# A change to a kernel

A Trainium2 kernel in raw Bass. Each change is traced through the code before it is run; then its result is given, and at the end why.

## The inputs

From the reference program:

~~~python
kernel_name = 'mk_adaln_d1_jaxref_r4_9c84b6'
~~~

The reference program's inputs, by name, type and shape:

~~~text
L0_attn_X: float32 [4, 512, 512]
L0_attn_W_in: float32 [1536, 512]
L0_attn_b_in: float32 [1536]
L0_attn_W_out: float32 [512, 512]
L0_attn_b_out: float32 [512]
L0_ffn_gate_w: float32 [64, 512]
L0_ffn_gu_w: float32 [64, 256, 512]
L0_ffn_dp_w: float32 [64, 512, 128]
L0_ffn_sh_gate_w: float32 [128, 512]
L0_ffn_sh_up_w: float32 [128, 512]
L0_ffn_sh_down_w: float32 [512, 128]
L0_ffn_sh_gate1_w: float32 [1, 512]
L0_c: float32 [4, 512]
L0_wmod: float32 [512, 3072]
~~~

## The kernel

This version passes the check below. Parts that the changes do not touch are left out, as marked.

~~~python
from contextlib import ExitStack
import numpy as np
import concourse.bass as bass
from concourse import mybir
ALU = mybir.AluOpType
ACT = mybir.ActivationFunctionType
F32 = mybir.dt.float32
BF16 = mybir.dt.bfloat16
I32 = mybir.dt.int32
U32 = mybir.dt.uint32
P = 128
BATCH = 4
SEQ = 512
D = 512
KC = D // P
TPB = SEQ // P
TOKENS = BATCH * SEQ
TILES = TOKENS // P
# ... lines 19 to 22 left out
INNER = 128
EV = EXPERTS + 1
GU = 2 * INNER
# ... lines 26 to 30 left out
EXPERT_TILES = TOKENS * TOPK // P + EXPERTS
# ... lines 32 to 44 left out
NMOD = 6
# ... lines 46 to 53 left out
class Tally:
    def __init__(self, sem, start=0):
        self.sem, self.start, self.n = sem, start, 0
    def mark(self, ins):
        ins.then_inc(self.sem, 1)
        self.n += 1
        return self.start + self.n
def build(nc, x_in, w_in, b_col, b_row, w_out, b_out, gates, experts, c_t, w_mod, tables, rope_rows,
# ... lines 62 to 68 left out
    with ctx:
        def sb(name, shape, dt=F32):
            return ctx.enter_context(nc.sbuf_tensor(name, shape, dt))
        def sem(name):
            return ctx.enter_context(nc.semaphore(name))
# ... lines 74 to 81 left out
        kb, vb, rope_t, res_t = (region[4][:, i * D:(i + 1) * D] for i in range(4))
# ... lines 83 to 97 left out
        xn = sb("xn", [P, TPB, D])
        h2 = sb("h2", [P, TPB, D])
        h2T = sb("h2T", [P, KC, SEQ])
        rows_a = sb("rows_a", [P, 3, D])
# ... lines 102 to 118 left out
        stats = sb("stats", [P, TPB, 6])
        mean_var = sb("mean_var", [P, TILES, 2])
        rstd = sb("rstd", [P, TILES])
        shift = sb("shift", [P, TILES])
        std = sb("std", [P, TILES])
# ... lines 124 to 174 left out
                   ((16, 17, 18), (26, 27, 28)), ((20, 21, 22), (29, 30, 31))]
        back_half = [[(wqkv if h[0] >= 20 else front)[:, (h[0] % 20) * D:(h[0] % 20 + LATE // 2) * D]
                      .rearrange("p (k d) -> p k d", k=LATE // 2) for h in halves] for halves in back_at]
        back = [[half[:, k, :] for half in halves for k in range(LATE // 2)] for halves in back_half]
        early = ([wo[:, i, :] for i in range(4)] + [xn[:, i, :] for i in range(4)] + [h2[:, i, :] for i in range(4)]
                 + [rows_a[:, i, :] for i in range(3)] + [rows_b[:, i, :] for i in range(2)] + [bias_kv[:, i, :] for i in range(2)]
                 + [r[:, 2 * i:2 * i + 2, :].rearrange("p a c -> p (a c)") for r in (kcos, ksin) for i in range(2)]
                 + [qcos[:, :], qsin[:, :], shared_act[:, :], shared_inter[:, :]]
                 + [shared_w[:, i * D:(i + 1) * D] for i in range(3)] + [region[5][:, i * D:(i + 1) * D] for i in (2, 3)])
        early = [early[k * TILES:(k + 1) * TILES] for k in range(EARLY)]
        assert all(len(e) == TILES for e in early)
        modr = [h2[0:BATCH, 0:3, :], h2T[0:BATCH, 0:3, :]]
        bout_r = h2[0:BATCH, 3, :]
        first = [h2T[0:BATCH, 3, :], shared_inter[0:BATCH, :]]
        mod_t = [shared_w[0:BATCH, i * D:(i + 1) * D] for i in range(3)]
# ... lines 190 to 196 stand in the diff
        s_wmod_part = [sem(f"s_wmod0_{k}") for k in range(KC)]
        s_wmod = [sem(f"s_wmod{i}") for i in range(NMOD)]
        s_x0 = sem("s_x0")
        s_x1 = sem("s_x1")
        s_xrest = sem("s_xrest")
        s_win = [sem("s_win_q"), sem("s_win_k"), sem("s_win_v")]
        s_att = sem("s_att")
        s_late = sem("s_late")
        s_modw = sem("s_modw")
        s_rows_a = sem("s_rows_a")
        s_rows_b = sem("s_rows_b")
        s_rows_g = sem("s_rows_g")
        s_prefill = sem("s_prefill")
        s_h2w = sem("s_h2w")
        s_kept = sem("s_kept")
# ... lines 212 to 216 left out
        s_silu = sem("s_silu")
        s_mod = sem("s_mod")
        s_mod_late = sem("s_mod_late")
        s_modv = sem("s_modv")
        s_modT = sem("s_modT")
        s_modr = sem("s_modr")
        s_first = sem("s_first")
        s_cst = sem("s_cst")
        s_v = sem("s_v")
        s_vl = sem("s_vl")
        s_va = sem("s_va")
        s_vb = sem("s_vb")
        s_vq = sem("s_vq")
        s_vc = sem("s_vc")
        s_vd = sem("s_vd")
# ... lines 232 to 237 stand in the diff
        s_kv = sem("s_kv")
        s_kvr = sem("s_kvr")
        s_kro = sem("s_kro")
        s_ksq = sem("s_ksq")
        s_kvp = sem("s_kvp")
        s_rn = sem("s_rn")
        s_q = sem("s_q")
        s_qT = sem("s_qT")
        s_qro = sem("s_qro")
        s_as = sem("s_as")
        s_ar = sem("s_ar")
        s_arow = sem("s_arow")
        s_woa = sem("s_woa")
        s_o = sem("s_o")
        s_or = sem("s_or")
# ... lines 253 to 314 left out
        def x_at(g):
            return x[:, bass.ds(g * D, D)]
# ... lines 317 to 320 left out
        FIRST_TURN = (3, 5, 6, 7)
        LAST = BATCH - 1
        KEPT, HELD = 1, 2
        h2T_of = {0: h2T, KEPT: hT, HELD: h2T, LAST: xn}
# ... lines 325 to 328 left out
        HT = TPB // 2
        def finish_h2(eng, b, tiles=range(TPB)):
            eng.wait_ge(s_rows_b, 32 * (b + 1))
            eng.wait_ge(s_tpC, KC * (b + 1))
            for i in tiles:
                eng.tensor_tensor(h2[:, i, :], h2[:, i, :], rows_b[:, 0, :], ALU.mult).then_inc(s_h2m, 1)
                eng.wait_ge(s_h2m, TPB * b + i + 1)
                eng.tensor_tensor(h2[:, i, :], h2[:, i, :], rows_b[:, 1, :], ALU.add).then_inc(s_h2, 1)
# ... lines 337 to 340 left out
        def _(sp):
            sp.dma_start(cT[:, :], c_t).then_inc(s_cT, 16)
            def load_wmod(m):
                sp.dma_start(wmod[m], w_mod[:, :, m * D:(m + 1) * D]).then_inc(s_wmod[m], 16)
# ... lines 345 to 362 left out
            def load_rows_a(b):
                for m in range(3):
                    sp.dma_start(rows_a[:, m, :], mod_row(m, b)).then_inc(s_rows_a, 16)
# ... lines 366 to 375 left out
            sp.dma_start(x_tiles[:, TPB:2 * TPB, :], x_view[1]).then_inc(s_x1, 16)
# ... lines 377 to 387 left out
            def next_rows_a(b):
                sp.wait_ge(s_woa, KC * b)
                sp.wait_ge(s_res, TPB * b)
# ... lines 391 to 443 left out
            def all_landed(e):
                tiles = sp.value_load(cum_i[0:1, e:e + 1], min_val=e, max_val=EXPERT_TILES)
                for j, landed in enumerate(s_sc):
                    sp.wait_ge(landed, ((tiles + (YBUFS - 1 - j)) >> (YBUFS.bit_length() - 1)) * 16)
# ... lines 448 to 493 left out
        def _(pool):
            pool.iota(tbl[:, :], pattern=[[0, DUMMY_COL + 1]], base=PAIRS, channel_multiplier=0).then_inc(s_fill, 1)
            pool.iota(pair[:, :, :], pattern=[[P * TOPK, TILES], [1, TOPK]], base=0, channel_multiplier=TOPK).then_inc(s_fill, 1)
            pool.iota(first_row[:, :], pattern=[[TOKENS, EXPERTS]], base=0, channel_multiplier=0).then_inc(s_fill, 1)
            def put_pair(b, i, k, done):
                pool.indirect_dma_start(
                    out=slots[:, :], out_offset=bass.IndirectOffsetOnAxis(ap=place[b % 2][:, i, k:k + 1], axis=0),
                    in_=pair[:, b * TPB + i, k:k + 1], in_offset=None).then_inc(done, 16)
            def scatter(b, first, last):
                pool.wait_ge(s_place, b + 1)
                for n in range(first, last):
                    put_pair(b, n // TOPK, n % TOPK, s_scat[b % 2])
            def scatter_picks(i, tiles):
                for k in PICKS[i]:
                    for n in tiles:
# ... lines 509 to 514 stand in the diff
                for n in range(0, TOPK * TPB, TOPK):
                    scatter(b, n, n + TOPK)
                    landed(b, n + TOPK)
            pool.wait_ge(s_place, LAST + 1)
            scatter_picks(0, range(HT))
            pool.wait_ge(s_place, LAST + 2)
            scatter_picks(0, range(HT, TPB))
            scatter_picks(1, range(TPB))
            def gather(t, s):
                if not (isinstance(t, int) and t < ROUND):
                    pool.wait_ge(s_T, t - ROUND + 1)
                    pool.wait_ge(s_wgt, t - ROUND + 1)
                apart(pool)
                pool.indirect_dma_start(
                    out=xg[s], out_offset=None, in_=h2_rows[:, :],
# ... lines 530 to 544 left out
            def first_gathers(tiles):
                for n in tiles:
# ... lines 547 to 570 left out
            for g in range(FIRST_SUMS, TILES):
                pool.tensor_tensor(early[0][g], early[0][g], early[1][g], ALU.add).then_inc(s_pool_sum, 1)
        @block.scalar
        def _(sc):
            sc.wait_ge(s_cT, 16)
            sc.activation(silu_c[:, :], cT[:, :], ACT.Silu).then_inc(s_silu, 1)
            def norm1(b):
                sc.wait_ge(s_mv, b + 1)
                if b:
                    sc.wait_ge(s_tpA, KC * b)
                    sc.wait_ge(s_res, TPB * b)
                for i in range(TPB):
                    sc.activation(xn[:, i, :], x_at(b * TPB + i), ACT.Identity, bias=shift[:, b * TPB + i:b * TPB + i + 1],
                                  scale=rstd[:, b * TPB + i:b * TPB + i + 1]).then_inc(s_xn, 1)
            def turned_h(b, part=range(KC)):
# ... lines 586 to 588 left out
                for c in part:
                    sc.wait_ge(s_tpA, KC * b + c + 1)
                    at = c * BATCH + b
                    sc.activation(hT[:, c, :], bank[c % 2 if b else FIRST_TURN[c]][:, :], ACT.Identity, bias=firstc[:, at:at + 1],
                                  scale=firstc[:, KC * BATCH + at:KC * BATCH + at + 1]).then_inc(s_hT, 1)
            def key_norms(b, tiles=range(TPB)):
                for i in tiles:
# ... lines 596 to 612 left out
            def norm2(b):
# ... lines 614 to 616 left out
                for i in range(TPB):
                    sc.activation(h2[:, i, :], x_at(b * TPB + i), ACT.Identity, bias=shift2[:, i:i + 1],
                                  scale=rstd2[:, i:i + 1]).then_inc(s_xn2, 1)
            def turned_h2(b, part=range(KC)):
                if b == HELD:
                    sc.wait_ge(s_kept, 16)
                elif b:
# ... lines 624 to 631 left out
            def norm2_half(b, j):
# ... lines 633 to 635 left out
                for i in range(HT * j, HT * j + HT):
                    sc.activation(h2[:, i, :], x_at(b * TPB + i), ACT.Identity, bias=shift2[:, i:i + 1],
                                  scale=rstd2[:, i:i + 1]).then_inc(s_xn2, 1)
            def turned_h2_half(b, j):
                sc.wait_ge(s_res, TPB * BATCH)
                for c in range(KC):
                    sc.wait_ge(s_tpC, KC * b + 2 * j + c // 2 + 1)
                    at = c * BATCH + b
                    sc.activation(xn[:, c, HT * P * j:HT * P * (j + 1)],
# ... lines 645 to 714 left out
            def round_act(r):
                for s in range(ROUND):
# ... lines 717 to 719 left out
                    elif s + 1 < ROUND:
# ... lines 721 to 735 left out
        def _(ve):
            def step(t, ins):
                ve.wait_ge(t.sem, t.mark(ins))
            t0 = Tally(s_v)
            ve.memset(ones_bf[:, :], 1.0).then_inc(s_cst, 1)
            ve.memset(ones1[:, :], 1.0).then_inc(s_cst, 1)
            step(t0, ve.memset(heads[:, :], 0.0))
            for i in range(TPB):
                ve.memset(heads[i * QUAD:i * QUAD + 1, :], 1.0).then_inc(s_cst, 1)
            ve.memset(mask[:, :, 0:1], 1.0).then_inc(s_cst, 1)
            ve.memset(seen[:, TPB, :], 0.0).then_inc(s_cst, 1)
            def one_over_root(t, n, to, last, cols=slice(0, TPB)):
                step(t, ve.tensor_scalar(to.bitcast(I32), var[:, n, cols].bitcast(I32), 1, 0x7fffffff,
                                         ALU.logical_shift_right, ALU.bitwise_xor))
                step(t, ve.tensor_scalar(to, to, ROOT_GUESS, None, ALU.mult))
                for i in range(3):
                    step(t, ve.scalar_tensor_tensor(out=corr[:, n, cols], in0=to, scalar=-0.5, in1=to, op0=ALU.mult, op1=ALU.mult))
                    step(t, ve.tensor_tensor(corr[:, n, cols], corr[:, n, cols], var[:, n, cols], ALU.mult))
                    done = ve.scalar_tensor_tensor(out=to, in0=corr[:, n, cols], scalar=1.5, in1=to, op0=ALU.add, op1=ALU.mult)
                    if last is None or i < 2:
# ... lines 756 to 768 stand in the diff
                    c = t.mark(ve.bn_aggr(mean_var[:, b * TPB + i, :], stats[:, i, :]))
                ve.wait_ge(s_vl, c)
                step(t, ve.tensor_scalar(var[:, 0, :], mean_var[:, at, 1], LN_EPS, None, ALU.add))
                one_over_root(t, 0, rstd[:, at], None)
                step(t, ve.tensor_tensor(std[:, at], var[:, 0, :], rstd[:, at], ALU.mult))
                ve.scalar_tensor_tensor(out=shift[:, at], in0=mean_var[:, at, 0], scalar=-1.0, in1=rstd[:, at],
                                        op0=ALU.mult, op1=ALU.mult).then_inc(s_mv, 1)
            def residual(b, tiles=range(TPB)):
                for i in tiles:
                    g = b * TPB + i
                    ve.wait_ge(s_rows_a, 48 * (b + 1))
                    ve.wait_ge(s_xn, g + 1)
                    if g:
# ... lines 782 to 788 stand in the diff
            stats1(0)
            ve.wait_ge(s_const, 16)
            ve.tensor_copy(tri_bf[:, :], const[:, C_TRI:C_TRI + P]).then_inc(s_cst, 1)
            ve.wait_ge(s_mod, 2)
            t0.mark(ve.tensor_copy(first[0], mod_bank[0]))
            step(t0, ve.tensor_scalar(first[1], mod_bank[1], 1.0, None, ALU.add))
            ve.nop().then_inc(s_first, 1)
            ve.wait_ge(s_modT, 1)
            ve.tensor_copy(firstc[:, :], bank[2][:, 0:2 * KC * BATCH]).then_inc(s_modv, 1)
            def away_from_zero(m, to):
                g = mod_bank[m]
                if m >= 3:
                    ve.wait_ge(s_mod_late, 3)
                else:
                    ve.wait_ge(s_mod, m + 1)
                t0.mark(ve.tensor_scalar(mod_t[0], g, 0.0, 2.0, ALU.is_ge, ALU.mult))
                step(t0, ve.tensor_scalar(mod_t[2], g, -1.0, 0.25, ALU.mult, ALU.max))
                step(t0, ve.tensor_tensor(mod_t[1], g, mod_t[2], ALU.max))
                step(t0, ve.tensor_scalar(mod_t[2], mod_t[0], -1.0, None, ALU.add))
                step(t0, ve.tensor_tensor(to, mod_t[2], mod_t[1], ALU.mult))
            away_from_zero(2, modr[0][:, 0, :])
            ve.wait_ge(s_small, 32)
            step(t0, ve.tensor_tensor(mod_t[0], bout_r, first[0], ALU.add))
            t0.mark(ve.tensor_tensor(modr[0][:, 1, :], modr[0][:, 0, :], first[1], ALU.mult))
            step(t0, ve.tensor_tensor(modr[0][:, 2, :], modr[0][:, 0, :], mod_t[0], ALU.mult))
# ... lines 814 to 820 stand in the diff
                    if i or b:
                        ve.wait_ge(s_ksq, TPB * b + i)
                        ve.wait_ge(s_kvp, TPB * b + i)
                    t.mark(ve.tensor_tensor(kb, bank[2][:, :], bias_kv[:, 0, :], ALU.add))
                    ve.wait_ge(s_va, t.start + t.n)
                    ve.nop().then_inc(s_kvr, 1)
                    t.mark(ve.tensor_tensor(rope_t[:, 0:HALF], kb[:, HALF:ROT], ksin[:, i, 0:HALF], ALU.mult))
                    c = t.mark(ve.tensor_tensor(rope_t[:, HALF:ROT], kb[:, 0:HALF], ksin[:, i, HALF:ROT], ALU.mult))
                    ve.wait_ge(s_va, c)
# ... lines 830 to 835 stand in the diff
                    if i == 0 and b:
                        ve.wait_ge(s_as, b)
                    ve.tensor_tensor(kv[:, i, :], kb, vb, ALU.mult).then_inc(s_kvp, 1)
            def key_roots(b):
                t = Tally(s_va, VA * b + 6 * TPB)
                ve.wait_ge(s_ksq, TPB * (b + 1))
                step(t, ve.tensor_scalar(var[:, 2, :], ksq[:, :], 1e-24, None, ALU.max))
                if b:
                    ve.wait_ge(s_rn, b)
                    ve.wait_ge(s_ar, TPB * b)
                one_over_root(t, 2, krn[:, :], s_rn)
                assert t.n == VA - 6 * TPB, t.n
            def rope_queries(b):
                t = Tally(s_vq, VQ * b)
                ve.wait_ge(s_qT, KC * b + 2)
                if b:
                    ve.wait_ge(s_qro, 2 * b)
                t.mark(ve.tensor_tensor(rope_q[0], qT[:, 1, :], qsin[:, :], ALU.mult))
                c = t.mark(ve.tensor_tensor(rope_q[1], qT[:, 0, :], qsin[:, :], ALU.mult))
                ve.wait_ge(s_vq, c)
                t.mark(ve.tensor_tensor(qT[:, 0, :], qT[:, 0, :], qcos[:, :], ALU.mult))
                c = t.mark(ve.tensor_tensor(qT[:, 1, :], qT[:, 1, :], qcos[:, :], ALU.mult))
                ve.wait_ge(s_vq, c)
                ve.tensor_tensor(qT[:, 0, :], qT[:, 0, :], rope_q[0], ALU.subtract).then_inc(s_qro, 1)
                ve.tensor_tensor(qT[:, 1, :], qT[:, 1, :], rope_q[1], ALU.add).then_inc(s_qro, 1)
                assert t.n == VQ - 1, t.n
            def take_sums(b):
                ve.wait_ge(s_ar, TPB * (b + 1))
                if b:
                    ve.wait_ge(s_as, b)
                ve.tensor_copy(arow[:, :], bank[7][:, :]).then_inc(s_arow, 1)
            def weigh_w_out(b):
                t = Tally(s_vq, VQ * b + VQ - 1)
                ve.wait_ge(s_as, b + 1)
                ve.wait_ge(s_rows_a, 48 * (b + 1))
                if b:
                    ve.wait_ge(s_woa, KC * b)
                step(t, ve.tensor_copy(asum[:, :], bank[6][:, 0:KC]))
                if b:
                    ve.wait_ge(s_o, TPB * b)
                for k in range(KC):
                    ve.scalar_tensor_tensor(out=woa[:, k, :], in0=wo[:, k, :], scalar=asum[:, k:k + 1],
                                            in1=rows_a[:, 0, :], op0=ALU.mult, op1=ALU.mult).then_inc(s_woa, 1)
            VD = 5 + TPB
            def spots(b, at, t):
                step(t, ve.tensor_scalar(spot[:, at, :], ktop[:, b * TPB:(b + 1) * TPB, :][:, at, :], -1.0, None, ALU.add))
                t.mark(ve.tensor_scalar(spot_p[:, at, :], spot[:, at, :], P - 1, 10, ALU.bitwise_and, ALU.logical_shift_left))
                step(t, ve.tensor_scalar(spot_c[:, at, :], spot[:, at, :], 7, None, ALU.logical_shift_right))
                ve.tensor_tensor(place[b % 2][:, at, :], spot_c[:, at, :], spot_p[:, at, :], ALU.bitwise_or).then_inc(s_place, 1)
            def places(b):
                t = Tally(s_vd, VD * b)
# ... lines 887 to 893 left out
                ve.scalar_tensor_tensor(out=key[:, :, :], in0=rank_c[:, :, :], scalar=1.0, in1=mask[:, :, 1:EV],
                                        op0=ALU.add, op1=ALU.mult).then_inc(s_key, 1)
                ve.wait_ge(s_key, b + 1)
                for i in range(TPB):
                    c = t.mark(ve.max(ktop[:, b * TPB + i, :], key[:, i, :]))
# ... lines 899 to 903 left out
            def weights(b):
                t = Tally(s_vw, (TPB + 2) * b)
# ... lines 906 to 908 left out
                for i in range(TPB):
                    t.mark(ve.scalar_tensor_tensor(out=wtok[:, i, :], in0=etop[:, i, :], scalar=1.0, in1=mask[:, i, 1:EV],
                                                   op0=ALU.mult, op1=ALU.mult, accum_out=esum[:, i:i + 1]))
                step(t, ve.tensor_scalar(sh1[:, :], esh[:, :], 1.0, None, ALU.add))
                ve.reciprocal(gate_sh[:, b * TPB:(b + 1) * TPB], sh1[:, :]).then_inc(s_gate, 1)
                step(t, ve.reciprocal(rsum[:, :], esum[:, :]))
                ve.tensor_tensor(wtok[:, :, :], wtok[:, :, :], rsum[:, :].unsqueeze(2).to_broadcast([P, TPB, EXPERTS]),
                                 ALU.mult).then_inc(s_wt, 1)
            VB = 3 * TPB + 12
            def add_x(b, i, t=None):
                t = t or Tally(s_vb, VB * b + 3 * i)
# ... lines 920 to 922 left out
                g = x_at(b * TPB + i)
                ve.wait_ge(s_o, TPB * b + i + 1)
                ve.wait_ge(s_res, TPB * b + i + 1)
                step(t, ve.tensor_tensor(g, bank[4 + i % 2][:, :], g, ALU.add))
                ve.nop().then_inc(s_or, 1)
                step(t, ve.bn_stats(stats2[:, i, :], g))
                apart(ve)
                step(t, ve.bn_aggr(mean_var2[:, i, :], stats2[:, i, :]))
            def roots2(b):
                t = Tally(s_vb, VB * b + 3 * TPB)
                step(t, ve.tensor_scalar(var[:, 1, :], mean_var2[:, :, 1], LN_EPS, None, ALU.add))
                one_over_root(t, 1, rstd2[:, :], None)
                ve.scalar_tensor_tensor(out=shift2[:, :], in0=mean_var2[:, :, 0], scalar=-1.0,
                                        in1=rstd2[:, :], op0=ALU.mult, op1=ALU.mult).then_inc(s_mv2, 1)
                assert t.n == VB - 3 * TPB
            def roots2_half(b, j, t):
                at = slice(HT * j, HT * j + HT)
                step(t, ve.tensor_scalar(var[:, 1, at], mean_var2[:, at, 1], LN_EPS, None, ALU.add))
                one_over_root(t, 1, rstd2[:, at], None, at)
                ve.scalar_tensor_tensor(out=shift2[:, at], in0=mean_var2[:, at, 0], scalar=-1.0,
                                        in1=rstd2[:, at], op0=ALU.mult, op1=ALU.mult).then_inc(s_mv2, 1)
            def choose_half(b, j, t):
# ... lines 945 to 953 left out
                for i in range(TPB)[at]:
                    c = t.mark(ve.max(topv[:, i, :], logit[:, i, 1:EV]))
                ve.wait_ge(s_vc, c)
                for i in range(TPB)[at]:
                    c = t.mark(ve.match_replace(replaced[:, i, :], topv[:, i, :], logit[:, i, 1:EV], NEG))
                ve.wait_ge(s_vc, c)
                step(t, ve.tensor_tensor(mask[:, at, 1:EV], replaced[:, at, :], logit[:, at, 1:EV], ALU.not_equal))
                for i in range(TPB)[at]:
                    step(t, ve.tensor_tensor(seen[:, i + 1, :], seen[:, i, :], mask[:, i, :], ALU.add))
                    ve.nop().then_inc(s_mask, 1)
                if j == 1:
                    ve.tensor_scalar(ntop[:, :], topv[:, :, 0], -1.0, None, ALU.mult).then_inc(s_top, 1)
            def places_half(b, j, t):
# ... lines 967 to 976 left out
                ve.scalar_tensor_tensor(out=key[:, at, :], in0=rank_c[:, at, :], scalar=1.0, in1=mask[:, at, 1:EV],
                                        op0=ALU.add, op1=ALU.mult).then_inc(s_key, 1)
                ve.wait_ge(s_key, b + 1 + j)
                for i in range(TPB)[at]:
                    c = t.mark(ve.max(ktop[:, b * TPB + i, :], key[:, i, :]))
# ... lines 982 to 984 left out
            def choose(b):
                t = Tally(s_vc, VC * b)
# ... lines 987 to 994 left out
                for i in range(TPB):
                    c = t.mark(ve.max(topv[:, i, :], logit[:, i, 1:EV]))
                ve.wait_ge(s_vc, c)
                ve.tensor_scalar(ntop[:, :], topv[:, :, 0], -1.0, None, ALU.mult).then_inc(s_top, 1)
                for i in range(TPB):
                    t.mark(ve.match_replace(replaced[:, i, :], topv[:, i, :], logit[:, i, 1:EV], NEG))
                ve.wait_ge(s_vc, t.start + t.n)
                step(t, ve.tensor_tensor(mask[:, :, 1:EV], replaced[:, :, :], logit[:, :, 1:EV], ALU.not_equal))
                for i in range(TPB):
                    step(t, ve.tensor_tensor(seen[:, i + 1, :], seen[:, i, :], mask[:, i, :], ALU.add))
                    ve.nop().then_inc(s_mask, 1)
                assert t.n == VC, t.n
            def shared_inner(b):
# ... lines 1008 to 1010 left out
                ve.tensor_tensor(inter_of[b], bank[gate_banks[b] + 1][:, :], act_of[b], ALU.mult).then_inc(s_shi, 1)
            def scale_down(b):
                ve.wait_ge(s_rows_g, 16 * BATCH)
                ve.wait_ge(s_shw, 16)
                ve.tensor_tensor(down_w[b], shared_w[:, KC * GU:WROW], rows_g[:, b, :], ALU.mult).then_inc(s_dw, 1)
            def shared_sum(b, tiles=range(TPB)):
                for i in tiles:
                    g = b * TPB + i
                    ve.wait_ge(s_shd, g + 1)
                    ve.scalar_tensor_tensor(out=x_at(g), in0=bank[down_banks[b][i]][:, :], scalar=gate_sh[:, g:g + 1],
                                            in1=x_at(g), op0=ALU.mult, op1=ALU.add).then_inc(s_sht, 1)
            def tokens(t, n):
                col = ve.value_load(plan[0:1, 0, bass.ds(t, 1)], min_val=0, max_val=DUMMY_COL)
                if not (isinstance(t, int) and t < ROUND):
                    ve.wait_ge(s_T, t - ROUND + 1)
                ve.tensor_scalar(gid[:, n:n + 1], tbl[:, bass.ds(col, 1)], TOPK.bit_length() - 1, None,
                                 ALU.logical_shift_right).then_inc(s_gid, 1)
            def first_tokens(tiles):
                for n in tiles:
# ... lines 1030 to 1051 stand in the diff
                    for i in range(TPB):
                        add_x(b, i)
                        if b == 1:
                            shared_sum(0, range(i, i + 1))
                        if i + 1 < TPB:
                            residual(b + 1, range(i, i + 1))
                    roots2(b)
                    keys_values(b + 1, range(0, 2))
                    residual(b + 1, range(TPB - 1, TPB))
                    if b + 2 < BATCH:
                        stats1(b + 2)
                    choose(b)
                    keys_values(b + 1, range(2, 3))
                    places(b)
                    keys_values(b + 1, range(3, 4))
# ... lines 1067 to 1069 left out
                    take_sums(b + 1)
                    finish_h2(ve, b, range(0, HT))
                    weigh_w_out(b + 1)
# ... lines 1073 to 1076 left out
                else:
                    tb, tc, td = Tally(s_vb, VB * b), Tally(s_vc, VC * b), Tally(s_vd, VD * b)
# ... lines 1079 to 1094 left out
                    step(t0, ve.tensor_scalar(count_f[:, :], count_i[:, :], float(P - 1), None, ALU.add))
# ... lines 1096 to 1100 left out
                    step(t0, ve.tensor_scalar(col_step[:, :], tiles_f[:, :], -1.0, float(SLOT_COLS), ALU.mult, ALU.add))
# ... lines 1102 to 1104 left out
                    t0.mark(ve.tensor_copy(cum_i[:, :], bank[6][0:1, 8:8 + EV]))
                    step(t0, ve.tensor_scalar(rounds_f[:, :], bank[6][0:1, 8 + EV - 1:8 + EV], -1.0, None, ALU.add))
# ... lines 1107 to 1111 left out
                    t0.mark(ve.tensor_tensor(plan_f[:, 0, :], bank[7][0:1, 0:PLAN], const[0:1, C_FLAT:C_FLAT + PLAN], ALU.add))
# ... lines 1113 to 1125 left out
            def gated(t, s):
# ... lines 1127 to 1130 left out
                ve.scalar_tensor_tensor(out=inter[s % 2], in0=bank[2 + s % 2][:, INNER:GU],
                                        scalar=wgt[:, s:s + 1], in1=act[s % 2],
                                        op0=ALU.mult, op1=ALU.mult).then_inc(s_in, 1)
# ... lines 1134 to 1173 left out
            tf = Tally(s_fm)
            def late_pair(g, into):
                part = back[g % BACK]
                ve.wait_ge(s_fl[g % BACK][1], 16 * (g // BACK + 1))
                step(tf, ve.tensor_tensor(part[4], part[4], part[5], ALU.add))
                ve.tensor_tensor(into[g], into[g], part[4], ALU.add).then_inc(s_pre, 1)
            def early_pair(g):
                ve.tensor_tensor(early[0][g], early[0][g], early[1][g], ALU.add).then_inc(s_esum, 1)
# ... lines 1182 to 1185 left out
            ve.wait_ge(s_pre, BACK)
            for g in range(FIRST_SUMS):
                early_pair(g)
            for g in range(TILES):
                if g < FIRST_SUMS:
                    ve.wait_ge(s_esum, g + 1)
                else:
                    ve.wait_ge(s_pool_sum, g - FIRST_SUMS + 1)
                if g >= BACK:
                    late_pair(g, early[0])
                    ve.wait_ge(s_pre, g + 1)
                ve.wait_ge(s_ft, g + 1)
                step(tf, ve.tensor_tensor(early[0][g], early[0][g], sum_bank[g % BACK][:, :], ALU.add))
                step(tf, ve.tensor_tensor(early[0][g], early[0][g], rows_g[:, g // TPB, :], ALU.mult))
                ve.tensor_tensor(x_at(g), x_at(g), early[0][g], ALU.add).then_inc(s_fo, 1)
# ... lines 1201 to 1215 stand in the diff
                for k in range(KC):
                    for m in ms:
                        q = (NMOD - 1 - m) * QUAD
                        mm = pe.matmul(mod_bank[m], silu_c[:, k * BATCH:(k + 1) * BATCH], wmod[m][:, k, :],
                                       start=(k == 0), stop=(k == KC - 1), tile_position=(0, q))
# ... lines 1221 to 1227 stand in the diff
                    if c == 0:
                        pe.wait_ge(s_xn, i + 1)
                    mm = pe.transpose(bank[FIRST_TURN[c]][:, i * P:(i + 1) * P], xn[:, i, c * P:(c + 1) * P], ident)
                mm.then_inc(s_tpA, 1)
            pe.wait_ge(s_first, 1)
            for m in range(2):
                for c in range(KC):
# ... lines 1235 to 1241 stand in the diff
                        pe.wait_ge(s_h2T, KC * (b - 1))
                    if c < 2 and b:
                        pe.wait_ge(s_hT, KC * b)
                    if c >= 2:
                        pe.wait_ge(s_hT, KC * b + c - 1)
                    for i in range(TPB):
                        if c == 0:
                            pe.wait_ge(s_xn, TPB * b + i + 1)
# ... lines 1250 to 1262 stand in the diff
            def queries(b, part=range(KC)):
                for c in part:
                    if c < 2 and b:
                        pe.wait_ge(s_or, TPB * b)
                    if c >= 2:
                        pe.wait_ge(s_qT, KC * b + c - 1)
                    for k in range(KC):
                        mm = pe.matmul(bank[4 + c % 2][:, :], win[:, k, c * P:(c + 1) * P], hT[:, k, :],
                                       start=(k == 0), stop=(k == KC - 1))
                    mm.then_inc(s_q, 1)
            def sum_keys(b):
                pe.wait_ge(s_rn, b + 1)
                pe.wait_ge(s_kvp, TPB * (b + 1))
                if b:
                    pe.wait_ge(s_top, b)
                for i in range(TPB):
                    at = slice(i * QUAD, (i + 1) * QUAD)
                    mm = pe.matmul(bank[7][at, :], krn[:, i:i + 1].to_broadcast([P, QUAD]), kv[:, i, :], start=True, stop=True,
                                   tile_position=(0, i * QUAD))
                    mm.then_inc(s_ar, 1)
            def turn_sums(b):
                pe.wait_ge(s_arow, b + 1)
                pe.wait_ge(s_cst, 2 + TPB)
                if b:
                    pe.wait_ge(s_woa, KC * b)
                if b >= 2:
                    pe.wait_ge(s_rd, b - 1)
                for c in range(KC):
                    mm = pe.matmul(bank[6][:, c:c + 1], arow[:, c * P:(c + 1) * P], heads[:, :], start=True, stop=True)
                mm.then_inc(s_as, 1)
            def project(b, i):
# ... lines 1294 to 1299 left out
                for k in range(KC):
                    mm = pe.matmul(bank[4 + i % 2][:, :], qT[:, k, i * P:(i + 1) * P], woa[:, k, :],
                                   start=(k == 0), stop=(k == KC - 1))
                mm.then_inc(s_o, 1)
            def turn_h2(b, part=range(KC)):
                pe.wait_ge(s_xn2, TPB * (b + 1))
                pe.wait_ge(s_hT, KC * min(b + 2, BATCH))
                if b:
                    pe.wait_ge(s_h2T, KC * b)
                for c in part:
                    if c >= 2:
                        pe.wait_ge(s_h2T, KC * b + c - 1)
                    for i in range(TPB):
                        mm = pe.transpose(bank[c % 2][:, i * P:(i + 1) * P], h2[:, i, c * P:(c + 1) * P], ident)
                    mm.then_inc(s_tpC, 1)
            def score(b):
# ... lines 1316 to 1319 left out
                for i in range(TPB):
                    for k in range(KC):
                        mm = pe.matmul(bank[7][:, i * EV:(i + 1) * EV], h2T[:, k, i * P:(i + 1) * P], gate_w[:, k, :],
                                       start=(k == 0), stop=(k == KC - 1))
                    mm.then_inc(s_g, 1)
            def turn_h2_half(b, j):
                pe.wait_ge(s_xn2, TPB * b + HT * (j + 1))
                pe.wait_ge(s_hT, KC * BATCH)
                pe.wait_ge(s_h2T, KC * b + KC * j)
                for c in range(KC):
                    for i in range(HT):
                        o = HT * P * (c % 2) + i * P
                        mm = pe.transpose(bank[c // 2][:, o:o + P], h2[:, HT * j + i, c * P:(c + 1) * P], ident)
                    if c % 2:
                        mm.then_inc(s_tpC, 1)
            def score_half(b, j):
# ... lines 1336 to 1338 left out
                for i in range(HT * j, HT * j + HT):
                    for k in range(KC):
                        mm = pe.matmul(bank[7][:, i * EV:(i + 1) * EV], xn[:, k, i * P:(i + 1) * P], gate_w[:, k, :],
                                       start=(k == 0), stop=(k == KC - 1))
                    mm.then_inc(s_g, 1)
            def shared_gate_up(b, halves=range(2)):
# ... lines 1345 to 1354 left out
                for j in halves:
                    for k in range(KC):
                        at = k * GU + j * INNER
                        mm = pe.matmul(bank[gate_banks[b] + j][:, :], shared_w[:, at:at + INNER], h2T_of[b][:, k, :],
                                       start=(k == 0), stop=(k == KC - 1))
                if j == 1:
                    mm.then_inc(s_shg, 1)
            def shared_down(b, tiles=range(TPB)):
                pe.wait_ge(s_shi, b + 1)
                pe.wait_ge(s_dw, b + 1)
                for i in tiles:
# ... lines 1366 to 1375 left out
                    pe.matmul(bank[down_banks[b][i]][:, :], inter_of[b][:, i * P:(i + 1) * P], down_w[b],
                              start=True, stop=True).then_inc(s_shd, 1)
            def rank(b, tiles=range(TPB)):
                pe.wait_ge(s_woa, KC * (b + 1))
                if b:
                    pe.wait_ge(s_rd, b)
                for i in tiles:
                    pe.wait_ge(s_mask, TPB * b + i + 1)
                    o = bank[6][:, 8 + i * EV:8 + (i + 1) * EV]
                    pe.matmul(o, tri_bf[:, :], mask[:, i, :], start=True, stop=False)
                    pe.matmul(o, ones_bf[:, :], seen[:, i, :], start=False, stop=True).then_inc(s_rk, 1)
            pe.wait_ge(s_win[1], 16)
            keys_values(0, (0, 0))
            pe.wait_ge(s_win[2], 16)
            keys_values(0, *[(i, j) for i in range(TPB) for j in range(2)][1:])
# ... lines 1391 to 1406 stand in the diff
            pe.wait_ge(s_cst, 5 + TPB)
            for b in range(BATCH):
                for i in range(TPB):
                    project(b, i)
                    if i == 0 and b + 1 < BATCH:
                        turn_h(b + 1, range(2, KC))
                    if b == 1:
                        shared_down(0, range(i, i + 1))
                if b == LAST:
                    turn_h2_half(b, 0)
                    score_half(b, 0)
                    turn_h2_half(b, 1)
                    rank(b, range(0, HT))
                    score_half(b, 1)
                    rank(b, range(HT, TPB))
                else:
                    keys_values(b + 1, (0, 0), (0, 1), (1, 0))
                    turn_h2(b, range(0, 2))
                    keys_values(b + 1, (1, 1))
                    turn_h2(b, range(2, KC))
                    keys_values(b + 1, (2, 0))
                    score(b)
                    keys_values(b + 1, (2, 1), (3, 0))
                    rank(b)
                    keys_values(b + 1, (3, 1))
                    queries(b + 1, range(0, 2))
                    sum_keys(b + 1)
                    queries(b + 1, range(2, 3))
                    turn_sums(b + 1)
                    queries(b + 1, range(3, KC))
# ... lines 1437 to 1456 left out
            def turn(t, r, s):
# ... lines 1458 to 1460 left out
                for k in range(KC):
                    mm = pe.transpose(bank[s % 2][:, k * P:(k + 1) * P], xg[s][:, k * P:(k + 1) * P], ident)
                mm.then_inc(s_T, 1)
            def gate_up(t, s, w):
                for k in range(KC):
                    mm = pe.matmul(bank[2 + s % 2][:, 0:GU], xT[s % 4][:, k, :], wqkv[:, bass.ds(w + k * GU, GU)],
                                   start=(k == 0), stop=(k == KC - 1))
                mm.then_inc(s_G, 1)
# ... lines 1469 to 1551 left out
def _layout(i):
# ... lines 1553 to 1555 left out
    chunks = lambda a: np.ascontiguousarray(a.reshape(KC, P, -1).transpose(1, 0, 2))
    w_in = chunks(g["L0_attn_W_in"][qkv].T)
    b_in = g["L0_attn_b_in"][qkv]
    w_out = chunks(g["L0_attn_W_out"].T[order])
    gates = chunks(np.concatenate([g["L0_ffn_sh_gate1_w"], g["L0_ffn_gate_w"]]).T)
# ... lines 1561 to 1565 left out
    w_mod = chunks(g["L0_wmod"])
# ... lines 1567 to 1585 left out
~~~

## The check

Each version is built for the chip and then run in the instruction-level simulator with its race detector on. The run must end, and the outputs must be finite and agree with the reference within bounds. A version can fail by a data race, a semaphore race, a deadlock, NaN or inf, wrong values, a read of memory that it has not written, or a refusal by the build. The simulator fills memory that was never written with NaN and refuses most reads of bytes that still belong to an earlier tile.

## Change 1, to the kernel above

~~~diff
--- before.py
+++ after.py
@@ -190,7 +190,7 @@
         bank = [ctx.enter_context(nc.psum_tensor(f"bank{i}", [P, 512], F32)) for i in range(8)]
         sum_bank = [bank[i] for i in (0, 1, 2, 3, 6)]
         QUAD = P // TPB
-        mod_bank = [bank[m][0:BATCH, :] for m in (0, 1, 4)] + [bank[6][q * QUAD:q * QUAD + BATCH, :] for q in (2, 1, 0)]
+        mod_bank = [bank[0][0:BATCH, :], bank[1][QUAD:QUAD + BATCH, :], bank[4][0:BATCH, :]] + [bank[6][q * QUAD:q * QUAD + BATCH, :] for q in (2, 1, 0)]
         s_const = sem("s_const")
         s_cT = sem("s_cT")
         s_small = sem("s_small")
@@ -232,6 +232,7 @@
         s_mv = sem("s_mv")
         s_xn = sem("s_xn")
         s_pres = sem("s_pres")
+        s_first_res = sem("s_first_res")
         s_res = sem("s_res")
         s_tpA = sem("s_tpA")
         s_hT = sem("s_hT")
@@ -509,6 +510,15 @@
                         put_pair(LAST, n, k, s_scat_last[i])
             def landed(b, n):
                 pool.wait_ge(s_scat[b % 2], 16 * (TOPK * TPB * (b // 2) + n))
+            pool.wait_ge(s_rows_a, 48)
+            for i in range(TPB):
+                pool.wait_ge(s_xn, i + 1)
+                if i:
+                    pool.wait_ge(s_res, i)
+                pool.tensor_tensor(res_t, rows_a[:, 1, :], xn[:, i, :], ALU.mult).then_inc(s_first_res, 1)
+                pool.tensor_tensor(x_at(i), x_at(i), rows_a[:, 2, :], ALU.add).then_inc(s_first_res, 1)
+                pool.wait_ge(s_first_res, 2 * i + 2)
+                pool.tensor_tensor(x_at(i), x_at(i), res_t, ALU.add).then_inc(s_res, 1)
             pool.wait_ge(s_prefill, 16)
             pool.wait_ge(s_fill, 3)
             for b in range(BATCH - 1):
@@ -756,13 +766,16 @@
                         step(t, done)
                     else:
                         done.then_inc(last, 1)
-            def stats1(b):
-                t = Tally(s_vl, (2 * TPB + 13) * b)
+            def stats1_of(b, t, tiles):
+                if b:
+                    ve.wait_ge(s_mv, b)
+                for i in tiles:
+                    t.mark(ve.bn_stats(stats[:, i, :], x_at(b * TPB + i)))
+            def stats1(b, t=None, tiles=range(TPB)):
+                t = t or Tally(s_vl, (2 * TPB + 13) * b)
                 at = slice(b * TPB, (b + 1) * TPB)
-                if b:
-                    ve.wait_ge(s_mv, b)
-                for i in range(TPB):
-                    a = t.mark(ve.bn_stats(stats[:, i, :], x_at(b * TPB + i)))
+                stats1_of(b, t, tiles)
+                a = t.start + t.n
                 for i in range(TPB):
                     ve.wait_ge(s_vl, a - TPB + 1 + i)
                     apart(ve)
@@ -782,7 +795,7 @@
                         ve.wait_ge(s_res, g)
                     ve.scalar_tensor_tensor(out=res_t, in0=rows_a[:, 1, :], scalar=std[:, g:g + 1], in1=xn[:, i, :],
                                             op0=ALU.add, op1=ALU.mult).then_inc(s_pres, 1)
-                    ve.wait_ge(s_pres, g + 1)
+                    ve.wait_ge(s_pres, g - TPB + 1)
                     ve.scalar_tensor_tensor(out=x_at(g), in0=res_t, scalar=mean_var[:, g, 0:1], in1=rows_a[:, 2, :],
                                             op0=ALU.add, op1=ALU.add).then_inc(s_res, 1)
             ve.wait_ge(s_x0, 16)
@@ -814,7 +827,7 @@
             ve.nop().then_inc(s_modr, 1)
             VA = TPB * 6 + 11
             VQ = 4 + 1
-            def keys_values(b, tiles=range(TPB)):
+            def keys_values(b, tiles=range(TPB), between=None):
                 for i in tiles:
                     t = Tally(s_va, VA * b + 6 * i)
                     ve.wait_ge(s_kv, 2 * TPB * b + 2 * i + 1)
@@ -830,6 +843,8 @@
                     step(t, ve.tensor_tensor(kb[:, 0:ROT], kb[:, 0:ROT], kcos[:, i, :], ALU.mult))
                     step(t, ve.tensor_tensor(kb[:, 0:ROT], kb[:, 0:ROT], rope_t[:, 0:ROT], ALU.add))
                     ve.nop().then_inc(s_kro, 1)
+                    if between:
+                        between(i)
                     ve.wait_ge(s_kv, 2 * TPB * b + 2 * i + 2)
                     step(t, ve.tensor_tensor(vb, bank[3][:, :], bias_kv[:, 1, :], ALU.add))
                     ve.nop().then_inc(s_kvr, 1)
@@ -1030,22 +1045,25 @@
                     ve.wait_ge(s_tbl[PART_OF_TILE[n]], 16)
                     tokens(n, n)
             ve.wait_ge(s_att, 16 * 3)
-            keys_values(0)
+            t1 = Tally(s_vl, 2 * TPB + 13)
+            def first_stats(i):
+                if i >= 2:
+                    ve.wait_ge(s_x1, 16)
+                    stats1_of(1, t1, [i - 2])
+            keys_values(0, between=first_stats)
             key_roots(0)
-            residual(0)
-            ve.wait_ge(s_x1, 16)
-            stats1(1)
             away_from_zero(5, modr[1][:, 2, :])
             ve.wait_ge(s_mod_late, 3)
             t0.mark(ve.tensor_scalar(modr[1][:, 0, :], mod_bank[4], 1.0, None, ALU.add))
             step(t0, ve.tensor_copy(modr[1][:, 1, :], mod_bank[3]))
             ve.nop().then_inc(s_modr, 1)
+            take_sums(0)
+            stats1(1, t1, range(2, TPB))
             ve.wait_ge(s_late, 16 * 4)
             rope_queries(0)
-            take_sums(0)
+            weigh_w_out(0)
             ve.wait_ge(s_modT, 2)
             ve.tensor_copy(secondc[:, :], bank[0][:, 0:2 * KC * BATCH]).then_inc(s_modv, 1)
-            weigh_w_out(0)
             ve.wait_ge(s_xrest, 16 * (BATCH - 2))
             for b in range(BATCH):
                 if b + 1 < BATCH:
@@ -1201,15 +1219,16 @@
         @block.tensor
         def _(pe):
             pe.wait_ge(s_silu, 1)
-            def modulate(m):
-                if m:
-                    pe.wait_ge(s_wmod[m], 16)
-                for k in range(KC):
+            def modulate(m, chunks=range(KC)):
+                for k in chunks:
                     if m == 0:
                         pe.wait_ge(s_wmod_part[k], 16)
+                    elif k == 0:
+                        pe.wait_ge(s_wmod[m], 16)
                     mm = pe.matmul(mod_bank[m], silu_c[:, k * BATCH:(k + 1) * BATCH], wmod[m][:, k, :],
-                                   start=(k == 0), stop=(k == KC - 1))
-                mm.then_inc(s_mod, 1)
+                                   start=(k == 0), stop=(k == KC - 1), tile_position=(0, QUAD if m == 1 else 0))
+                if k == KC - 1:
+                    mm.then_inc(s_mod, 1)
             def modulate_side_by_side(ms):
                 for m in ms:
                     pe.wait_ge(s_wmod[m], 16)
@@ -1221,7 +1240,10 @@
                         if k == KC - 1:
                             mm.then_inc(s_mod_late, 1)
             modulate(0)
-            modulate(1)
+            modulate(1, range(0, 2))
+            for k in range(2):
+                modulate(2, [k])
+                modulate(1, [2 + k])
             pe.wait_ge(s_const, 16)
             for c in range(KC):
                 for i in range(TPB):
@@ -1235,7 +1257,7 @@
                     at = (m * KC + c) * BATCH
                     mm = pe.transpose(bank[2][:, at:at + BATCH], first[m][:, c * P:(c + 1) * P], ident[0:BATCH, 0:BATCH])
             mm.then_inc(s_modT, 1)
-            modulate(2)
+            modulate(2, range(2, KC))
             def turn_h(b, part=range(KC)):
                 for c in part:
                     if c < 2 and b >= 2:
@@ -1250,13 +1272,16 @@
                         mm = pe.transpose(bank[c % 2][:, i * P:(i + 1) * P], xn[:, i, c * P:(c + 1) * P], ident)
                     mm.then_inc(s_tpA, 1)
             def keys_values(b, *groups):
-                pe.wait_ge(s_hT, KC * (b + 1))
+                if b:
+                    pe.wait_ge(s_hT, KC * (b + 1))
                 if b >= 2:
                     pe.wait_ge(s_sht, TPB)
                 for i, j in groups or [(i, j) for i in range(TPB) for j in range(2)]:
                     if i or b:
                         pe.wait_ge(s_kvr, 2 * TPB * b + 2 * (i - 1) + j + 1)
                     for k in range(KC):
+                        if b == 0 and i == 0:
+                            pe.wait_ge(s_hT, k + 1)
                         mm = pe.matmul(bank[2 + j][:, :], hT[:, k, i * P:(i + 1) * P],
                                        win[:, k, (j + 1) * D:(j + 2) * D], start=(k == 0), stop=(k == KC - 1))
                     mm.then_inc(s_kv, 1)
@@ -1391,16 +1416,17 @@
             modulate_side_by_side(range(3, NMOD))
             pe.wait_ge(s_modr, 1)
             pe.wait_ge(s_win[0], 16)
-            queries(0, range(0, 3))
+            queries(0, range(0, 1))
+            sum_keys(0)
+            queries(0, range(1, 2))
+            turn_sums(0)
+            queries(0, range(2, KC))
             pe.wait_ge(s_modr, 2)
-            sum_keys(0)
-            queries(0, range(3, KC))
             for m in range(2):
                 for c in range(KC):
                     at = (m * KC + c) * BATCH
                     mm = pe.transpose(bank[0][:, at:at + BATCH], modr[1][:, m, c * P:(c + 1) * P], ident[0:BATCH, 0:BATCH])
             mm.then_inc(s_modT, 1)
-            turn_sums(0)
             pe.wait_ge(s_modv, 2)
             turn_h(1, range(0, 2))
             pe.wait_ge(s_late, 16 * 4)
~~~

### Trace

1. Hunks in order.
- `mod_bank[1]` moves to partitions 32–35 of bank 1.
- New semaphore `s_first_res`.
- Pool takes over `residual(0)`, writing `res_t` and `x_at(0..3)` and incrementing `s_res`.
- `stats1` is split into `stats1_of` and the rest.
- The DVE `residual` waits `s_pres` at `g - TPB + 1`.
- `keys_values` on DVE gains `between`.
- The DVE start-up is reordered: `stats1(1)`, `take_sums(0)`, `weigh_w_out(0)`.
- PE `modulate` works in chunks, with 1 and 2 interleaved and a tile position.
- PE `keys_values(0)` waits `s_hT` per chunk.
- PE `sum_keys(0)` and `turn_sums(0)` move ahead of `s_modr` 2.

2. Pool arithmetic. The old result was `(rows1+std)*xn + mean + rows2`. Since `shift` is -mean*rstd and `std` is var*rstd, `xn*std+mean` gives x back. The new sum `x + rows2 + rows1*xn` is the same value up to rounding.

3. Pool ordering.
- i=0: `wait_ge(s_rows_a, 48)` and `s_xn` 1. ACT incremented `s_xn` after reading x, behind `s_mv` 1, which follows DVE's `s_x0` wait. So x is loaded, and both bn_stats and ACT have finished reading tile 0.
- The two products raise `s_first_res` to 2. `wait_ge(s_first_res, 2 * i + 2)` is the full total, so completion order between them is immaterial.
- i=3: the wait is for 8, again all of them. `res_t` is rewritten only after `wait_ge(s_res, i)`, so the third op's read of the previous trip is finished.
- The Trainium skill's GPSIMD page warns that consecutive Pool instructions are no barrier between cores. Every dependent pair here has a semaphore wait. PSUM is not touched, and all operands are SBUF tiles of [128, 512].

4. Does `s_res` mix two incrementers? DVE's first `residual` is g=4, and `ve.wait_ge(s_res, g)` needs all four Pool increments. Values 1–4 come only from Pool, and later values only from DVE, ordered behind them. `s_pres` at g=4 is the first increment and the wait is for 1; at g=15 it is for 12. Those agree.

5. Does anything rely on `s_res` 4 implying DVE progress? `norm1(1)` overwrites `xn`, whose readers are PE (`s_tpA` 4) and Pool (`s_res` 4); both are waited for. `next_rows_a(1)` also waits `s_woa` 4. `add_x` waits `s_res` itself.

6. Is `res_t`, part of region[4], still holding weights when Pool writes early? The allocation is left out. Rows can exist only after `s_modr` 1, which follows DVE's `s_mod` 3 wait, so modulations 0–2 are finished. DVE writes `kb` and `vb` in the same region before PE's late modulation. The printed lines show no conflict.

7. `stats1`. `t1` starts at 21. Batch 0 counts 4 + 4 + 1 + 11 + 1 = 21, which matches. `first_stats(2)` and `first_stats(3)` issue tiles 0 and 1 after `s_x1` 16. The later call issues tiles 2 and 3, giving `t1.n` 4 and `a` = 25. The waits are 22..25, one per tile in order. `stats` is free because `stats1_of` waits `s_mv` 1. A `Tally` has no truth method, so `t or Tally(...)` keeps `t1`. For b=2, `a = t.start + t.n` equals the last mark as before.

8. `between(i)` runs after `s_kro` and uses `s_vl`, not `s_va`, so the count of 6 per tile in `s_va` stays.

9. `modulate`. Bank 0 takes m=0 whole, `s_mod` 1. Then (1: k0,k1), (2:k0), (1:k2), (2:k1), (1:k3). `if k == KC - 1` fires at the last, `s_mod` 2; the rest of m=2 gives `s_mod` 3. The order 1, 2, 3 matches DVE's waits 2 and 3. `wmod[2]` is waited for at its k=0. Its load condition is among the left-out SP lines, so an early wait there cannot be checked against them. The open groups lie in banks 1 and 4, while the transposes between use banks 3, 5, 6, 7 and 2. No `first_mm` clears another group's bits.

10. Tile position. The output starts at partition 32 and `tile_position=(0, QUAD)` is column 32. The skill's TensorE page ties the column tile to the output's start partition, so it is legal. The (0,0) matmuls write partition 0. `first[1]` has a single tensor input, from PSUM partition 32, and writes partition 0; the bank 6 reads already cross quadrants in this way.

11. PE `keys_values(0)`. For (0,0), k=0 waits `s_hT` 1. Bank 2 still held the `firstc` source. ACT's first turned chunk uses `firstc`, so it must be behind `s_modv` 1; that wait sits in left-out lines 586–588, which the change leaves alone. Bank 3 held turned chunk 0, evacuated by `s_hT` 1. k=3 waits 4, which covers every later group and banks 5 and 7. `hT[:, k, :]` is read only after k+1.

12. `queries(0, range(0, 1))` writes bank 4 after `s_modr` 1, when DVE has read `mod_bank[2]`. Chunk 1 uses bank 5, freed by `s_hT` 4. `sum_keys(0)` writes bank 7, likewise free, behind `s_rn` 1 and `s_kvp` 4.

13. Does `turn_sums(0)` now clear bank 6 while modulations 3–5 are unread? It precedes `pe.wait_ge(s_modr, 2)`. Its own wait is `s_arow` 1. That increment comes from `take_sums(0)`, which DVE issues after `step(t0, ve.tensor_copy(modr[1][:, 1, :], mod_bank[3]))`. That step waits for the full `s_v` count, covering the reads of `mod_bank[5]`, `[4]` and `[3]`. The order is closed transitively, and the same chain rules out a bank 6 collision.

14. Deadlock search. DVE `take_sums(0)` needs `s_ar` 4, from PE `sum_keys(0)`, which needs `queries(0, 0)` (no `s_qT` wait) and `s_rn`, already issued from `key_roots(0)`. PE `turn_sums(0)` needs `s_arow`, whose DVE predecessors need `s_mod_late` 3, issued earlier on PE. Query chunks 2 and 3 need ACT evacuations. If ACT has `norm1(1)` before them, it needs `s_mv` 2, available after `take_sums(0)`, and `s_res` 4 from Pool. Neither leans on later queries. PE's `s_modv` 2 follows DVE `weigh_w_out(0)`, which needs `s_as` 1, already behind. No cycle appears.

15. `weigh_w_out(0)` keeps its own `s_rows_a` wait and runs after `s_late` and `rope_queries(0)`, so `s_vq` goes 4 then 5 as before. It reads bank 6 after `s_as` 1, while PE works in banks 4, 5 and 0. `secondc` still waits `s_modT` 2, and bank 0 is rewritten by `turn_h(1)` only after `s_modv` 2.

16. Weighing. No fault was found. The riskiest new access is the write of bank 6 in `turn_sums(0)` ahead of `s_modr` 2, closed by `pe.wait_ge(s_arow, b + 1)` with DVE's preceding step. The residual risk is in left-out SP and ACT lines. The forecast is a pass.

Verdict before the run: it passes the check (chance of passing: 85 in 100).

### Result

The version passed the check. It also gave the right result on a Trainium2 chip.

## Why change 1 passed

A near version was refused by the build:

~~~text
ValueError: I-631: Engine Pool is invalid for TensorScalarPtr instruction. Must be DVE. A scalar_tensor_tensor runs only on the Vector engine (DVE), and the compiler refuses the program. Use nc.vector.scalar_tensor_tensor
  line 1609, in kernel: build(nc, *args, out)
  line 493, in build: @block.gpsimd
  line 517, in _: pool.scalar_tensor_tensor(out=res_t, in0=rows_a[:, 1, :], scalar=std[:, i:i + 1], in1=xn[:, i, :],
~~~

From that version to this one:

~~~diff
--- before.py
+++ after.py
@@ -233,4 +233,5 @@
         s_xn = sem("s_xn")
         s_pres = sem("s_pres")
+        s_first_res = sem("s_first_res")
         s_res = sem("s_res")
         s_tpA = sem("s_tpA")
@@ -515,9 +516,8 @@
                 if i:
                     pool.wait_ge(s_res, i)
-                pool.scalar_tensor_tensor(out=res_t, in0=rows_a[:, 1, :], scalar=std[:, i:i + 1], in1=xn[:, i, :],
-                                          op0=ALU.add, op1=ALU.mult).then_inc(s_pres, 1)
-                pool.wait_ge(s_pres, i + 1)
-                pool.scalar_tensor_tensor(out=x_at(i), in0=res_t, scalar=mean_var[:, i, 0:1], in1=rows_a[:, 2, :],
-                                          op0=ALU.add, op1=ALU.add).then_inc(s_res, 1)
+                pool.tensor_tensor(res_t, rows_a[:, 1, :], xn[:, i, :], ALU.mult).then_inc(s_first_res, 1)
+                pool.tensor_tensor(x_at(i), x_at(i), rows_a[:, 2, :], ALU.add).then_inc(s_first_res, 1)
+                pool.wait_ge(s_first_res, 2 * i + 2)
+                pool.tensor_tensor(x_at(i), x_at(i), res_t, ALU.add).then_inc(s_res, 1)
             pool.wait_ge(s_prefill, 16)
             pool.wait_ge(s_fill, 3)
@@ -796,5 +796,5 @@
                     ve.scalar_tensor_tensor(out=res_t, in0=rows_a[:, 1, :], scalar=std[:, g:g + 1], in1=xn[:, i, :],
                                             op0=ALU.add, op1=ALU.mult).then_inc(s_pres, 1)
-                    ve.wait_ge(s_pres, g + 1)
+                    ve.wait_ge(s_pres, g - TPB + 1)
                     ve.scalar_tensor_tensor(out=x_at(g), in0=res_t, scalar=mean_var[:, g, 0:1], in1=rows_a[:, 2, :],
                                             op0=ALU.add, op1=ALU.add).then_inc(s_res, 1)
@@ -1061,6 +1061,6 @@
             stats1(1, t1, range(2, TPB))
             ve.wait_ge(s_late, 16 * 4)
+            rope_queries(0)
             weigh_w_out(0)
-            rope_queries(0)
             ve.wait_ge(s_modT, 2)
             ve.tensor_copy(secondc[:, :], bank[0][:, 0:2 * KC * BATCH]).then_inc(s_modv, 1)
~~~

The easiest place to break was `residual(0)` moving to Pool. The near version carried the Vector form over as `pool.scalar_tensor_tensor(...)`, and the message states the rule: that instruction runs only on DVE, so the build refused it. This version uses three `pool.tensor_tensor` calls. They give the same value up to rounding, because `shift` is -mean·rstd and `std` is (var+eps)·rstd, so `xn*std+mean` is x itself.

The split creates two intermediate results, the product in `res_t` and the sum in `x_at(i)`, that the third instruction reads. `pool.wait_ge(s_first_res, 2 * i + 2)` is the full total (2, 4, 6, 8), so neither can be missing. The skill's GPSIMD page asks for such a wait where cores differ. `s_pres` lost its four Pool increments, and `g - TPB + 1` makes DVE wait 1 at g=4 and 12 at g=15. With `g + 1` it would wait 5 after one increment.

The near version also had `weigh_w_out(0)` before `rope_queries(0)`. Its tally starts at 4, so its `step` waits `s_vq` 5 when only its own increment has arrived: a hang by the code, not run, since the build refused first. Here rope's four marks come first. `turn_sums(0)` ahead of `s_modr` 2 holds through `s_arow`.

The trace in hindsight. The forecast was right. Steps 2 to 4 decided it: the rewritten sum, the full `s_first_res` totals and the shifted `s_pres` wait. Step 13 closed bank 6. Step 3 says "two products" where the code has one product and one sum. Recounted: 21 marks in `s_vl` for batch 0, waits 22 to 25, `s_pres` 1 and 12, `s_vq` 4 then 5. Step 15 noted that last order without saying that the reverse order hangs. Step 3 checked memories and shapes but did not name which Pool opcodes are allowed, the point on which the near version was refused. Steps 6, 9, 11 and 14 rested partly on left-out lines (the region[4] layout, the `wmod[2]` load, the ACT lines for `firstc` and its queue order); the simulator and chip results raised no fault there.

To carry over. When an elementwise step moves from DVE to Pool, check that Pool may run that instruction, then recount every semaphore whose increments move or vanish. When calls sharing one tally swap places, check that each absolute wait can still be reached.
